# A change to a kernel

A Trainium2 kernel in raw Bass. Each change is traced through the code before it is run; then its result is given, and at the end why.

## The inputs

From the reference program:

~~~python
kernel_name = 'mk_gnn_resnorm_d4_gnn_r8_03eb74'
~~~

The reference program's inputs, by name, type and shape:

~~~text
x: float32 [1250, 1024]
src: int32 [21250]
dst: int32 [21250]
edge_type_8: int32 [21250]
L0_gnn_W: float32 [1024, 1024]
L0_gnn_b: float32 [1024]
L1_gnn_W_self0: float32 [1024, 1024]
L1_gnn_W_neigh0: float32 [1024, 1024]
L1_gnn_b0: float32 [1024]
L1_gnn_W_self1: float32 [1024, 1024]
L1_gnn_W_neigh1: float32 [1024, 1024]
L1_gnn_b1: float32 [1024]
L2_gnn_rms_w: float32 [1024]
L2_gnn_W_down: float32 [1024, 256]
L2_gnn_Wl: float32 [256, 256]
L2_gnn_Wr: float32 [256, 256]
L2_gnn_att: float32 [4, 64]
L2_gnn_W_up: float32 [256, 1024]
L3_gnn_weight: float32 [8, 1024, 1024]
L3_gnn_root: float32 [1024, 1024]
L3_gnn_bias: float32 [1024]
L3_gnn_w_gate: float32 [2048, 1024]
L3_gnn_b_gate: float32 [1024]
~~~

## The kernel

This version passes the check below. Parts that the changes do not touch are left out, as marked.

~~~python
from contextlib import ExitStack
import concourse.bass as bass
from concourse import mybir
F32 = mybir.dt.float32
F32R = mybir.dt.float32r
F16 = mybir.dt.float16
I32 = mybir.dt.int32
ALU = mybir.AluOpType
ACT = mybir.ActivationFunctionType
AX = mybir.AxisListType
N = 1250
D = 1024
NT = 10
EP = 125
ET = 170
NREL = 8
ROWS = [128] * 9 + [98]
HW = [640, 610]
HC = [[(0, 384), (384, 256)], [(0, 384), (384, 226)]]
CH = [(0, 418), (418, 416), (834, 416)]
TPAD = 1280
RPAD = 10240
LN_EPS = 1e-5
RMS_EPS = 1e-6
NEG = -3.0e38
XS = 1024.0
KB = 1024
BASE = 16512
class Sem:
    def __init__(self, h):
        self.h = h
        self.n = 0
class Queue:
    def __init__(self):
        self.items = []
        self.seen = {}
    def wait(self, tok):
        sem, v = tok
        if v > self.seen.get(sem, 0):
            self.seen[sem] = v
            self.items.append(lambda e: e.wait_ge(sem.h, v))
    def put(self, fn, deps, sem, k):
        last = {}
        for s, v in deps:
            last[s] = max(v, last.get(s, 0))
        for t in last.items():
            self.wait(t)
        if sem is None:
            self.items.append(fn)
            return None
        sem.n += k
        self.items.append(lambda e: fn(e).then_inc(sem.h, k))
        return (sem, sem.n)
    def run(self, e):
        for f in self.items:
            f(e)
def program(nc, x, xt, src, dst, ety, w0, b0, ws0, wn0, bb0, ws1, wn1, bb1, rmsw, wdown, wl, wr, att, wup,
            wrel, root, bias, wgate, bgate, out):
    ctx = ExitStack()
    with ctx:
        def sem(name):
            return Sem(ctx.enter_context(nc.semaphore(name)))
        def at(name, shape, dt, kb):
            return nc.alloc_sbuf_tensor_at(name, shape, dt, offset=BASE + int(kb * KB))
        def dram(name, shape):
            return nc.dram_tensor(name, shape, F32, kind="Internal").ap()
        T0 = [dram(f"T0_{i}", (TPAD, N)) for i in range(3)]
        TR = dram("TR", (RPAD, N))
        EM = dram("EM", (TPAD, N * 4))
        X1 = dram("X1", (N, D))
        X2 = dram("X2", (N, D))
        HD = dram("HD", (N, D))
        ZD = dram("ZD", (N, D))
        XL = dram("XL", (N, 256))
        XR = dram("XR", (N, 256))
        PE, DV, AC, PL, SP = Queue(), Queue(), Queue(), Queue(), Queue()
        P, V, A, G = sem("P"), sem("V"), sem("A"), sem("G")
        dmas = []
        def dsem(name):
            s = sem(name)
            dmas.append(s)
            return s
        def pe(fn, *deps):
            return PE.put(fn, deps, P, 1)
        def dv(fn, *deps, chain=True):
            if chain:
                DV.wait((V, V.n))
            return DV.put(fn, deps, V, 1)
        def ac(fn, *deps):
            return AC.put(fn, deps, A, 1)
        def pl(fn, *deps):
            return PL.put(fn, deps, G, 1)
        def dma(q, s, o, i, *deps, scattered=False):
            return q.put(lambda e: e.dma_start(o, i, allow_slow_non_contiguous=scattered), deps, s, 16)
        def barrier(also=()):
            for q in (PE, DV, AC, SP):
                for s in (P, V, A, *bar_dmas, *also):
                    q.wait((s, s.n))
        banks = [ctx.enter_context(nc.psum_tensor(f"ps{i}", [128, 512], F32)) for i in range(8)]
        free = [[] for _ in range(8)]
        turn = [0]
        def bank(n=8):
            b = turn[0] % n
            turn[0] += 1
            return b, banks[b]
        def mm(b, ap, pairs, *deps):
            for t in (*free[b], *deps):
                PE.wait(t)
            n = len(pairs)
            for q, (l, r) in enumerate(pairs):
                f = (lambda e, l=l, r=r, q=q: e.matmul(ap, l, r, start=(q == 0), stop=(q == n - 1)))
                tok = PE.put(f, (), P if q == n - 1 else None, 1)
            return tok
        ident = at("ident", [128, 128], F32, 0)
        lmask = at("lmask", [128, 128], F32, 0.5)
        zero = at("zero", [128, 250], F32, 1)
        neg = at("neg", [128, 250], F32, 2)
        bc = at("bc", [128, D], F32, 3)
        ei = at("ei", [EP, 3, ET], I32, 7)
        cnt = at("cnt", [EP, 2, ET], F32, 9)
        adr = at("adr", [EP, 2, ET], I32, 10.375)
        ef = at("ef", [EP, 3, ET], F32, 11.75)
        key = at("key", [EP, 2, ET], F32, 13.75)
        dup = at("dup", [EP, 2, ET], F32, 15.125)
        eqj = at("eqj", [EP, 2, 125], F32, 16.5)
        tt = [at(f"tt{i}", [128, 256], F32, 11.75 + i) for i in range(5)]
        trash_i = at("trash_i", [128, 2], I32, 17.5)
        trash = at("trash", [128, 2], F32, 17.53125)
        onesr = at("onesr", [128, 2], F32R, 17.5625)
        onesf = at("onesf", [128, 2], F32, 17.59375)
        rw = at("rw", [128, 8], F32, 17.625)
        brel = at("brel", [128, 8], F32, 17.65625)
        bg = at("bg", [128, 8], F32, 17.6875)
        ident16 = at("ident16", [128, 128], F16, 17.71875)
        deg = at("deg", [128, 10], F32, 17.96875)
        dis = at("dis", [128, 10], F32, 18.03125)
        dinv = at("dinv", [128, 10], F32, 18.09375)
        rms = at("rms", [128, 10], F32, 18.15625)
        t10 = at("t10", [128, 10], F32, 18.21875)
        mvb = at("mvb", [128, NT, 2], F32, 18.28125)
        rsd = at("rsd", [128, NT], F32, 18.375)
        vpe = at("vpe", [128, NT], F32, 18.4375)
        nmr = at("nmr", [128, NT], F32, 18.5)
        stb = at("stb", [128, NT, 4, 6], F32, 18.5625)
        O = 19.5
        g_zero = pl(lambda e: e.memset(zero[:, :], 0.0))
        g_neg = pl(lambda e: e.memset(neg[:, :], NEG))
        g0 = pl(lambda e: e.memset(ident[:, :], 0.0))
        g1 = pl(lambda e: e.memset(lmask[:, :], 1.0))
        pl(lambda e: e.affine_select(out=ident[:, :], in_=ident[:, :], compare_op=ALU.not_equal, fill=1.0, base=0,
                                     pattern=[[-1, 128]], channel_multiplier=1), g0)
        pl(lambda e: e.affine_select(out=lmask[:, :], in_=lmask[:, :], compare_op=ALU.is_gt, fill=0.0, base=0,
                                     pattern=[[-1, 128]], channel_multiplier=1), g1)
        pl(lambda e: e.iota(trash_i[:, 0:1], pattern=[[0, 1]], base=N * N, channel_multiplier=1))
        pl(lambda e: e.iota(trash_i[:, 1:2], pattern=[[0, 1]], base=NREL * N * N, channel_multiplier=1))
        g_const = pl(lambda e: e.memset(onesf[:, :], 1.0))
        def fill(s, table, value, r0, r1, *deps):
            n = (r1 - r0) // 128 * (table.shape[1] // 250)
            return dma(SP, s, table[r0:r1, :].rearrange("(p a) (b f) -> p (a b) f", p=128, f=250),
                       value[:, None, :].broadcast_to([128, n, 250]), *deps)
        s_e = dsem("s_e")
        for n, a in enumerate((src, dst, ety)):
            t_e = dma(SP, s_e, ei[:, n, :], a.rearrange("(p t) -> p t", t=ET))
        s_z0 = [dsem(f"s_z0{i}") for i in range(3)]
        t_z0 = []
        for i in range(3):
            t_z0.append(fill(s_z0[i], T0[i], zero, 0, TPAD, *(t_z0[-1:] or [g_zero])))
        s_w0 = dsem("s_w0")
        wt = at("wt", [128, 8, D], F32, O + 40)
        xin = at("xin", [128, 8, N], F32, O + 72)
        dma(SP, s_w0, xin[:, :, :], xt, t_z0[2])
        t_w0 = dma(SP, s_w0, wt[:, :, :], w0)
        s_bc = dsem("s_bc")
        t_b = dma(SP, s_bc, bc[:, :], b0.rearrange("(a n) -> a n", a=1).broadcast_to([128, D]))
        s_z1 = dsem("s_z1")
        for c in range(4):
            fill(s_z1, TR, zero, 1280 * c, 1280 * c + 1280, t_w0)
        t_ef = dv(lambda e: e.tensor_copy(ef[:, :, :], ei[:, :, :]), t_e)
        dv(lambda e: e.tensor_copy(trash[:, :], trash_i[:, :]), g_const, chain=False)
        dv(lambda e: e.tensor_copy(ident16[:, :], ident[:, :]), chain=False)
        dv(lambda e: e.tensor_copy(onesr[:, :], onesf[:, :]), chain=False)
        dv(lambda e: e.scalar_tensor_tensor(out=key[:, 0, :], in0=ef[:, 1, :], scalar=float(N), in1=ef[:, 0, :],
                                            op0=ALU.mult, op1=ALU.add))
        dv(lambda e: e.scalar_tensor_tensor(out=key[:, 1, :], in0=ef[:, 2, :], scalar=float(N), in1=ef[:, 0, :],
                                            op0=ALU.mult, op1=ALU.add))
        t_key = dv(lambda e: e.scalar_tensor_tensor(out=key[:, 1, :], in0=key[:, 1, :], scalar=float(N),
                                                    in1=ef[:, 1, :], op0=ALU.mult, op1=ALU.add))
        t_adr = {}
        def dedupe(w, t0, n):
            for g in range(t0, t0 + n, 4):
                ts = list(range(g, min(g + 4, t0 + n)))
                b, ps = bank()
                for t in free[b]:
                    PE.wait(t)
                for m, t in enumerate(ts):
                    tok = mm(b, ps[0:EP, 125 * m:125 * m + 125],
                             [(key[:, w, t:t + 1].broadcast_to([EP, EP]), ident[0:EP, 0:EP])], t_key, g_const)
                for m, t in enumerate(ts):
                    pv = ps[0:EP, 125 * m:125 * m + 125]
                    dv(lambda e, pv=pv, t=t: e.tensor_scalar(
                        out=eqj[:, 0, :], in0=pv, scalar1=key[:, w, t:t + 1], scalar2=0.0, op0=ALU.is_equal,
                        op1=ALU.add, accum_out=cnt[:, w, t:t + 1]), tok)
                    last = dv(lambda e, pv=pv, t=t: e.scalar_tensor_tensor(
                        out=eqj[:, 1, :], in0=pv, scalar=key[:, w, t:t + 1], in1=lmask[0:EP, 0:125],
                        op0=ALU.is_equal, op1=ALU.mult, accum_out=dup[:, w, t:t + 1]))
                free[b] = [last]
                yield
            s = slice(t0, t0 + n)
            dv(lambda e: e.tensor_scalar(out=dup[:, w, s], in0=dup[:, w, s], scalar1=1.0, scalar2=None, op0=ALU.min))
            dv(lambda e: e.tensor_scalar(out=ef[:, w, s], in0=key[:, w, s], scalar1=trash[0:EP, w:w + 1],
                                         scalar2=-1.0, op0=ALU.subtract, op1=ALU.mult))
            dv(lambda e: e.tensor_tensor(ef[:, w, s], ef[:, w, s], dup[:, w, s], ALU.mult))
            tok = dv(lambda e: e.tensor_tensor(adr[:, w, s], ef[:, w, s], key[:, w, s], ALU.add))
            for t in range(t0, t0 + n):
                t_adr[w, t] = tok
        for q in range(10):
            for _ in dedupe(0, 17 * q, 17):
                pass
        def scatter(s, table, w, t, bound, *deps):
            flat = table.rearrange("a b -> (a b)").rearrange("(c d) -> c d", d=1)
            return PL.put(lambda e: e.indirect_dma_start(
                out=flat, out_offset=bass.IndirectOffsetOnAxis(ap=adr[:, w, t:t + 1], axis=0),
                in_=cnt[:, w, t:t + 1], in_offset=None, bounds_check=bound, oob_is_err=True, compute_op=ALU.add),
                deps, s, 16)
        s_t0 = [dsem(f"s_t0{i}") for i in range(3)]
        order = ([0] * 9 + [0, 1] * 9 + [1, 2, 0] * ET)[:ET]
        for t, n in enumerate(order):
            s = s_t0[n]
            scatter(s, T0[n], 0, t, TPAD * N - 1, t_z0[n], (s, s.n), t_adr[0, t])
        t_t0 = [(s, s.n) for s in s_t0]
        bar_dmas = []
# ... lines 232 to 234 left out
        for i in range(NT):
            r = ROWS[i]
            for j in range(2):
                b, ps = bank()
                tok = mm(b, ps[0:r, :], [(xin[:, k, 128 * i:128 * i + r], wt[:, k, 512 * j:512 * j + 512])
                                         for k in range(8)], t_w0)
                free[b] = [dv(lambda e, i=i, j=j, r=r, ps=ps: e.tensor_tensor(
                    yraw[0:r, i, 512 * j:512 * j + 512], ps[0:r, :], bc[0:r, 512 * j:512 * j + 512], ALU.add),
# ... lines 243 to 245 left out
        for _ in more:
            pass
        bp = at("bp", [128, NT, N], F32R, O + 137)
        slab = [at(f"slab{i}", [128, N], F32, O + 111.5 + 5 * i) for i in range(5)]
        s_sl = [dsem(f"s_sl{i}") for i in range(5)]
        used = [[] for _ in range(5)]
        bd, psd = bank()
        t_ones = dv(lambda e: e.memset(deg[:, :], 1.0))
        for k in range(NT):
            r = ROWS[k]
            sl = [(3 * k + n) % 5 for n in range(3)]
            toks = [dma(SP, s_sl[a], slab[a][0:r, :], T0[n][128 * k:128 * k + r, :], t_t0[n], *used[a])
                    for n, a in enumerate(sl)]
            t0 = dv(lambda e, sl=sl, r=r: e.tensor_tensor(slab[sl[0]][0:r, :], slab[sl[0]][0:r, :], slab[sl[1]][0:r, :],
                                                          ALU.add), *toks[0:2], chain=False)
            t1 = dv(lambda e, sl=sl, r=r, k=k: e.scalar_tensor_tensor(
                out=bp[0:r, k, :], in0=slab[sl[0]][0:r, :], scalar=1.0, in1=slab[sl[2]][0:r, :], op0=ALU.mult,
                op1=ALU.add, accum_out=dinv[0:r, k:k + 1]), t0, toks[2], t_ones, chain=False)
            used[sl[1]] = [t0]
            used[sl[0]] = used[sl[2]] = [t1]
            t_bp = dv(lambda e, r=r, k=k: e.tensor_tensor(
                bp[0:r, k, 128 * k:128 * k + r], bp[0:r, k, 128 * k:128 * k + r].bitcast(F32), ident[0:r, 0:r], ALU.add))
        for i in range(NT):
            t_d = mm(bd, psd[0:ROWS[i], 2 * i:2 * i + 2],
                     [(bp[0:ROWS[k], k, 128 * i:128 * i + ROWS[i]], onesr[0:ROWS[k], :]) for k in range(NT)], t_bp)
        for c in range(4, 8):
            t_z1 = fill(s_z1, TR, zero, 1280 * c, 1280 * c + 1280)
        s_tr = dsem("s_tr")
        for t in range(ET):
            scatter(s_tr, TR, 1, t, RPAD * N - 1, t_z1, (s_tr, s_tr.n), t_adr[1, t])
        t_tr = (s_tr, s_tr.n)
        pv = psd[:, 0:20].rearrange("p (i c) -> p i c", c=2)
        dv(lambda e: e.tensor_copy(deg[:, 0:9], pv[:, 0:9, 0]), t_d)
        free[bd] = [dv(lambda e: e.tensor_copy(deg[0:98, 9:10], pv[0:98, 9:10, 0]))]
        def rsqrt(y, v, t, deps=()):
            s = ac(lambda e: e.activation(y, v, ACT.Sqrt), (V, V.n), *deps)
            dv(lambda e: e.reciprocal(y, y), s)
            dv(lambda e: e.tensor_tensor(t, v, y, ALU.mult))
            dv(lambda e: e.tensor_tensor(t, t, y, ALU.mult))
            dv(lambda e: e.tensor_scalar(out=t, in0=t, scalar1=-0.5, scalar2=1.5, op0=ALU.mult, op1=ALU.add))
            return dv(lambda e: e.tensor_tensor(y, y, t, ALU.mult))
        def stats(i, j, v, deps):
            return dv(lambda e: e.bn_stats(stb[0:ROWS[i], i, j, :], v), *deps, chain=False)
        def aggregate(i, n):
            r = ROWS[i]
            return dv(lambda e: e.bn_aggr(mvb[0:r, i, :], stb[0:r, i, 0:n, :].rearrange("p a b -> p (a b)")))
        def rstd(i0, i1):
            dv(lambda e: e.tensor_scalar(out=vpe[:, i0:i1], in0=mvb[:, i0:i1, 1], scalar1=LN_EPS, scalar2=None, op0=ALU.add))
            rsqrt(rsd[:, i0:i1], vpe[:, i0:i1], nmr[:, i0:i1])
            return dv(lambda e: e.scalar_tensor_tensor(out=nmr[:, i0:i1], in0=mvb[:, i0:i1, 0], scalar=-1.0,
                                                       in1=rsd[:, i0:i1], op0=ALU.mult, op1=ALU.mult))
# ... lines 297 to 300 left out
        for i in range(NT):
            r = ROWS[i]
            t1 = ac(lambda e, i=i, r=r: e.mul(yhi[0:r, i, :], yraw[0:r, i, :], dis[0:r, i:i + 1]), t_dis)
            t_y.append(dv(lambda e, i=i, r=r: e.scalar_tensor_tensor(
                out=ylo[0:r, i, :], in0=yraw[0:r, i, :], scalar=dis[0:r, i:i + 1], in1=yhi[0:r, i, :].bitcast(F32),
# ... lines 306 to 313 left out
        am = at("am", [128, NT, N], F32R, O + 78.5)
        zt = [at(f"zt{i}", [128, D], F32, kb) for i, kb in enumerate((3, 11.75, O + 128, O + 132))]
        s_xr = [dsem(f"s_xr{i}") for i in range(4)]
        s_xo = [dsem(f"s_xo{i}") for i in range(4)]
        def transpose_rows(i, tile, deps, split):
            r = ROWS[i]
            for h in range(2):
                b, ps = bank()
                for t in (*free[b], *deps):
                    PE.wait(t)
                for m in range(4):
                    k = 4 * h + m
                    f = (lambda e, k=k, m=m, ps=ps: e.transpose(
                        ps[:, 128 * m:128 * m + r], tile[0:r, 128 * k:128 * k + 128], ident[0:r, 0:r]))
                    tok = PE.put(f, (), P if m == 3 else None, 1)
                pv = ps[:, :].rearrange("p (m c) -> p m c", m=4)[:, :, 0:r]
                s = (slice(None), slice(4 * h, 4 * h + 4), slice(128 * i, 128 * i + r))
                if split:
                    t = ac(lambda e, pv=pv, s=s: e.activation(xth[s], pv, ACT.Copy), tok)
                    free[b] = [dv(lambda e, pv=pv, s=s: e.tensor_tensor(xtl[s], pv, xth[s].bitcast(F32), ALU.subtract),
                                  t, chain=False)]
                else:
                    free[b] = [ac(lambda e, pv=pv, s=s: e.activation(xT[s], pv, ACT.Copy), tok)]
            return tok
        def turn_counts(d):
            r = ROWS[d]
            for g in range(3):
# ... lines 341 to 344 left out
                for m, k in enumerate(ks):
                    f = (lambda e, m=m, k=k, ps=ps: e.transpose(
                        ps[0:ROWS[k], 128 * m:128 * m + r], bp[0:r, d, 128 * k:128 * k + ROWS[k]].bitcast(F32),
                        ident[0:r, 0:r]))
                    tok = PE.put(f, (), P if k == ks[-1] else None, 1)
                for k0, n, rk in ((4 * g, 4, 128),) if g < 2 else ((8, 1, 128), (9, 1, 98)):
                    pv = ps[0:rk, :].rearrange("p (m c) -> p m c", m=4)[:, k0 - 4 * g:k0 - 4 * g + n, 0:r]
                    o = am[0:rk, k0:k0 + n, 128 * d:128 * d + r]
                    if g == 1:
                        t = dv(lambda e, pv=pv, o=o: e.tensor_copy(o, pv), tok, chain=False)
                    else:
                        t = ac(lambda e, pv=pv, o=o: e.activation(o, pv, ACT.Copy), tok)
                    if k0 <= d < k0 + n:
                        blk = am[0:r, d, 128 * d:128 * d + r]
                        dv(lambda e: e.tensor_tensor(blk, blk.bitcast(F32), ident[0:r, 0:r], ALU.subtract), t, chain=False)
                free[b] = [t]
            return tok
        used = [[t_bp] for _ in range(4)]
        t_n = {}
        def turn_x1(i):
            used[i % 4].append(transpose_rows(i, zt[i % 4], [t_n[i]], i >= 8))
        for i in range(NT):
            r, a = ROWS[i], i % 4
            t_x = dma(SP, s_xr[a], zt[a][0:r, :], x[128 * i:128 * i + r, :], *used[a])
            for j in range(2):
                b, ps = bank()
                c = slice(512 * j, 512 * j + 512)
                tok = mm(b, ps[0:r, :], [(bp[0:ROWS[k], k, 128 * i:128 * i + r], y[0:ROWS[k], k, c])
                                         for k in range(NT) for y in (yhi, ylo)], t_y[9])
                free[b] = [dv(lambda e, i=i, r=r, a=a, c=c, ps=ps: e.scalar_tensor_tensor(
                    out=zt[a][0:r, c], in0=ps[0:r, :], scalar=dis[0:r, i:i + 1], in1=zt[a][0:r, c],
                    op0=ALU.mult, op1=ALU.add), tok, t_x, chain=False)]
                stats(i, j, zt[a][0:r, c], free[b])
            aggregate(i, 2)
            t_rs = rstd(i, i + 1)
            t_n[i] = ac(lambda e, i=i, r=r, a=a: e.activation(
                zt[a][0:r, :], zt[a][0:r, :], ACT.Identity, scale=rsd[0:r, i:i + 1], bias=nmr[0:r, i:i + 1]), t_rs)
            used[a] = [dma(AC, s_xo[a], X1[128 * i:128 * i + r, :], zt[a][0:r, :], t_n[i])]
            if i > 0:
                turn_x1(i - 1)
        t_bp_read = {}
        turn_x1(9)
        for d in (8, 9, 2, 3, 4, 5, 6, 7, 0, 1):
            t_bp_read[d] = turn_counts(d)
        t_x1 = (P, P.n)
        hhi = at("hhi", [128, NT, 256], F32R, O + 127.5)
        hlo = at("hlo", [128, NT, 256], F32R, O + 137.5)
        wb = [at(f"wb{i}", [128, 2, 8, 256], F32R, O + 147.5 + 16 * i) for i in range(2)]
        wp = [at(f"wp{i}", [128, 8, 128], F32, O + 179.5 + 4 * i) for i in range(2)]
        s_wp = [dsem(f"s_wp{i}") for i in range(2)]
        s_ho = [dsem(f"s_ho{i}") for i in range(5)]
        s_tx = [dsem(f"s_tx{i}") for i in range(5)]
        wp_used = [[t_bp_read[9]], [t_bp_read[9]]]
        wb_used = [[t_bp_read[5]], [t_bp_read[7]]]
        tt_used = [[] for _ in range(5)]
        wturn, tturn = [0], [0]
        def load_w(w, q, n):
            for m in range(2):
                a = wturn[0] % 2
                wturn[0] += 1
                t0 = dma(SP, s_wp[a], wp[a][:, :, :], w[2 * q + m], *wp_used[a])
                c = slice(128 * m, 128 * m + 128)
                t1 = ac(lambda e, a=a, c=c: e.activation(wb[n][:, 0, :, c], wp[a][:, :, :], ACT.Copy), t0, *wb_used[n])
                t2 = dv(lambda e, a=a, c=c: e.tensor_tensor(wb[n][:, 1, :, c], wp[a][:, :, :],
                                                            wb[n][:, 0, :, c].bitcast(F32), ALU.subtract), t1, chain=False)
                wp_used[a] = [t2]
            return t2
        def three(i, n):
            s = slice(128 * i, 128 * i + ROWS[i])
            return [p for k in range(8) for p in ((xth[:, k, s], wb[n][:, 0, k, :]), (xth[:, k, s], wb[n][:, 1, k, :]),
                                                  (xtl[:, k, s], wb[n][:, 0, k, :]))]
        def sage(ws, wn, t_n, ready, finish):
            t_xi = {0: ready(0)}
            for q in range(4):
                for i in range(NT):
                    r = ROWS[i]
                    if q == 0 and i + 1 < NT:
                        t_xi[i + 1] = ready(i + 1)
                    b, ps = bank()
                    tok = mm(b, ps[0:r, 0:256], three(i, 0), *t_n, *t_xi[i])
                    t1 = ac(lambda e, i=i, r=r, ps=ps: e.activation(hhi[0:r, i, :], ps[0:r, 0:256], ACT.Copy), tok)
                    t_h = dv(lambda e, i=i, r=r, ps=ps: e.tensor_tensor(
                        hlo[0:r, i, :], ps[0:r, 0:256], hhi[0:r, i, :].bitcast(F32), ALU.subtract), t1, chain=False)
                    free[b] = [t_h]
                    if q == 0 and i == 8:
                        t_s = [load_w(ws, 0, 1)]
                wb_used[0] = [tok]
                for i in range(NT):
                    r = ROWS[i]
                    b, ps = bank()
                    mm(b, ps[0:r, 0:256], three(i, 1), *t_s)
                    tok = mm(b, ps[0:r, 256:512], [(am[0:ROWS[k], k, 128 * i:128 * i + r], h[0:ROWS[k], k, :])
                                                   for k in range(NT) for h in (hhi, hlo)], t_h, (A, t_am_a), (V, t_am_v))
                    wb_used[1] = [tok]
                    free[b] = [finish(q, i, r, ps, tok)]
                    if i == 3 and q < 3:
                        t_n = [load_w(wn, q + 1, 0)]
                if q < 3:
                    t_s = [load_w(ws, q + 1, 1)]
        def load_bias(v, *deps):
            return dma(SP, s_bc, bc[:, :], v.rearrange("(a n) -> a n", a=1).broadcast_to([128, D]), *deps)
        t_am_a, t_am_v = A.n, V.n
        first = [load_w(wn0, 0, 0)]
        stores = [(s, s.n) for s in s_xo]
        for q in (DV, AC, SP):
            for t in stores:
                q.wait(t)
        t_b = load_bias(bb0, t_x1)
        s_em = dsem("s_em")
        for c in range(2):
            t_em = fill(s_em, EM, neg, 640 * c, 640 * c + 640, g_neg)
        def split_x1(i):
            if i >= 8:
                return [(A, t_am_a), (V, t_am_v)]
            s = (slice(None), slice(None), slice(128 * i, 128 * i + 128))
            t = ac(lambda e: e.activation(xth[s], xT[s], ACT.Copy))
            return [dv(lambda e: e.tensor_tensor(xtl[s], xT[s], xth[s].bitcast(F32), ALU.subtract), t, chain=False)]
        t_hd = {}
        def finish_inner(q, i, r, ps, tok):
            a = tturn[0] % 5
            tturn[0] += 1
            cq = slice(256 * q, 256 * q + 256)
            t = dv(lambda e: e.tensor_tensor(tt[a][0:r, :], ps[0:r, 0:256], bc[0:r, cq], ALU.add),
                   tok, t_b, *tt_used[a], chain=False)
            last = dv(lambda e: e.scalar_tensor_tensor(
                out=tt[a][0:r, :], in0=ps[0:r, 256:512], scalar=dinv[0:r, i:i + 1], in1=tt[a][0:r, :],
                op0=ALU.mult, op1=ALU.add), t, chain=False)
            t = ac(lambda e: e.activation(tt[a][0:r, :], tt[a][0:r, :], ACT.Relu), last)
            t_st = dma(AC, s_ho[a], HD[128 * i:128 * i + r, cq], tt[a][0:r, :], t)
            t_hd.setdefault(i, []).append(t_st)
            tt_used[a] = [t_st]
            return last
        sage(ws0, wn0, first, split_x1, finish_inner)
        NL = 4
        lt = [at(f"lt{i}", [128, D], F32, O + 163.5 + 4 * i) for i in range(NL)]
        s_lt = [dsem(f"s_lt{i}") for i in range(NL)]
        lt_used = [[(P, P.n)] for _ in range(NL)]
        t_lt = {}
        def load_h(i):
            r, a = ROWS[i], i % NL
            t_lt[i] = dma(SP, s_lt[a], lt[a][0:r, :], HD[128 * i:128 * i + r, :], *lt_used[a], *t_hd[i])
        first = [load_w(wn1, 0, 0)]
        t_b = load_bias(bb1, (V, V.n))
        for i in range(NL):
            load_h(i)
        def turn_h(i):
            lt_used[i % NL] = wb_used[1] = [transpose_rows(i, lt[i % NL], [t_lt[i]], True)]
            if i + NL < NT:
                load_h(i + NL)
            return [(A, A.n), (V, V.n)]
        zl = [at(f"zl{i}", [128, D], F32, kb) for i, kb in enumerate(
            (11.75, O + 147.5, O + 151.5, O + 155.5, O + 159.5, O + 179.5, O + 183.5))]
        NZ = len(zl)
        s_zl = [dsem(f"s_zl{i}") for i in range(NZ)]
        s_x2 = [dsem(f"s_x2{i}") for i in range(NZ)]
        t_zl, t_x2, z_rows = {}, {}, {}
        t3 = [at("t31", [128, 256], F32, 1), at("t32", [128, 256], F32, 2), tt[4]]
        def finish_outer(q, i, r, ps, tok):
            cq = slice(256 * q, 256 * q + 256)
            if q == 3 and i == 0:
                slots = [*tt_used[0], *tt_used[1], *tt_used[2], *tt_used[3]], *[wb_used[0]] * 4, *[wp_used[0] + wp_used[1]] * 2
                for m in range(NZ):
                    rm = ROWS[m]
# ... lines 508 to 531 left out
        def norm_x2(i, t):
            r, a = ROWS[i], i % NZ
            t_x2[i] = ac(lambda e: e.activation(zl[a][0:r, :], zl[a][0:r, :], ACT.Identity, scale=rsd[0:r, i:i + 1],
                                                bias=nmr[0:r, i:i + 1]), t_rs[i], *t)
            t_st[i] = dma(AC, s_x2[a], X2[128 * i:128 * i + r, :], zl[a][0:r, :], t_x2[i])
# ... lines 537 to 540 left out
        xlx = at("xlx", [128, NT, 4, 65], F32, O + 150)
# ... lines 542 to 596 left out
        def logits(z, tmp, tgt, m, xa, xb, *deps):
            pr = z.shape[0]
            dv(lambda e: e.tensor_tensor(z, xa, xb, ALU.add), *deps, chain=False)
            dv(lambda e: e.scalar_tensor_tensor(out=tmp.rearrange("p m f -> p (m f)"), in0=z.rearrange("p m f -> p (m f)"),
                                                scalar=0.2, in1=z.rearrange("p m f -> p (m f)"), op0=ALU.mult,
                                                op1=ALU.max))
            dv(lambda e: e.tensor_tensor(z, tmp, atb[0:pr, None, :].broadcast_to([pr, m, 256]), ALU.mult))
            return dv(lambda e: e.tensor_reduce(out=tgt, in_=z.rearrange("p m (h d) -> p (m h) d", h=4), axis=AX.X,
                                                op=ALU.add))
# ... lines 606 to 613 left out
        NB = 5
        gl = [at(f"gl{i}", [EP, NB, 256], F32, O + 40 + 5 * i) for i in range(2)]
        gr = [at(f"gr{i}", [EP, NB, 256], F32, O + 50 + 5 * i) for i in range(2)]
        ee = at("ee", [EP, ET, 4], F32, O + 60)
        s_g = [dsem(f"s_g{i}") for i in range(2)]
        s_sc = dsem("s_sc")
        t_ee = {}
        used = [[], []]
        LAG = 8
        def put_logits(t):
            PL.put(lambda e: e.indirect_dma_start(
                out=diag, out_offset=bass.IndirectOffsetOnAxis(ap=adr[:, 0, t:t + 1], axis=0),
                in_=ee[:, t, :], in_offset=None, bounds_check=TPAD * N - 1, oob_is_err=True),
                (t_ee[t], t_dg, (s_sc, s_sc.n)), s_sc, 16)
        for t in range(ET):
            a, m = (t // NB) % 2, t % NB
            for buf, tab, row in ((gl, XL, 0), (gr, XR, 1)):
                tok = PL.put(lambda e, buf=buf, tab=tab, row=row, a=a, m=m, t=t: e.indirect_dma_start(
                    out=buf[a][:, m, :], out_offset=None, in_=tab,
                    in_offset=bass.IndirectOffsetOnAxis(ap=ei[:, row, t:t + 1], axis=0)),
                    (t_xl, *used[a]), s_g[a], 16)
            if m == NB - 1:
                last = logits(gl[a][:, :, :], gr[a][:, :, :],
                              ee[:, t - NB + 1:t + 1, :].rearrange("p m h -> p (m h)"), NB,
                              gl[a][:, :, :], gr[a][:, :, :], tok)
                used[a] = [last]
                for q in range(t - NB + 1, t + 1):
                    t_ee[q] = last
            if t >= LAG:
                put_logits(t - LAG)
        for t in range(ET - LAG, ET):
            put_logits(t)
        t_sc = (s_sc, s_sc.n)
        for k in range(NT):
            rk = ROWS[k]
            blk = (lambda k=k, rk=rk: am[0:rk, k, 128 * k:128 * k + rk])
            t_am = dv(lambda e, blk=blk, rk=rk: e.tensor_tensor(blk(), blk().bitcast(F32), ident[0:rk, 0:rk],
                                                                ALU.add), chain=False)
        bar_dmas = [s_wd, s_xl, s_ed, *s_g]
        barrier()
        eb = [at(f"eb{i}", [128, N, 4], F32, O + 19.75 * i) for i in range(2)]
        pb = [at(f"pb{i}", [128, N], F32, O + 40 + 4.90625 * i) for i in range(6)]
        NPT = 11
        pt = [at(f"pt{i}", [128, 4, 128], F32, O + 128 + 2 * i) for i in range(NPT)]
        gn = at("gn", [128, NT, 256], F32, O + 160.25)
        gT = at("gT", [128, 2, N], F32, O + 170.25)
        wu = at("wu", [128, 2, D], F32, O + 180.25)
        mx = at("mx", [128, 2, 4], F32, O + 69.5)
        rd = at("rd", [128, 2, 4], F32, O + 69.5625)
        s_eb = [dsem(f"s_eb{i}") for i in range(2)]
        t_wu = dma(SP, s_wd, wu[:, :, :], wup.rearrange("(k p) n -> p k n", p=128))
        t_exp, t_eb, eb_used, t_max = {}, {}, [[], []], {}
        pt_used = [[] for _ in range(NPT)]
        pb_used = [[] for _ in range(6)]
        pturn = [0]
        parts_of, t_sum, t_gn = {}, {}, {}
        def load_logits(i):
            r, a = ROWS[i], i % 2
            t_eb[i] = dma(SP, s_eb[a], eb[a][0:r, :, :], EM[128 * i:128 * i + r, :].rearrange("p (s h) -> p s h", h=4),
                          t_sc, *eb_used[a])
        def maxima(i, h):
            r, a = ROWS[i], i % 2
            t_max[i, h] = dv(lambda e: e.tensor_reduce(
                out=mx[0:r, a, h:h + 1], in_=eb[a][0:r, :, h], axis=AX.X, op=ALU.max, negate=True),
                t_eb[i], *eb_used[a], chain=False)
        def exponentials(i, h):
            r, a, n = ROWS[i], i % 2, (4 * i + h) % 6
            t_exp[i, h] = ac(lambda e: e.activation(pb[n][0:r, :], eb[a][0:r, :, h], ACT.Exp, bias=mx[0:r, a, h:h + 1]),
                             t_max[i, h], *pb_used[n])
            if h == 3:
                eb_used[a] = [t_exp[i, h]]
        def turn_over(i, h):
            r, s = ROWS[i], (4 * i + h) % 6
            parts_of[i, h] = []
            for g in range(3):
                ks = list(range(4 * g, min(4 * g + 4, NT)))
                b, ps = bank(6)
                for t in (*free[b], t_exp[i, h]):
                    PE.wait(t)
                for m, k in enumerate(ks):
                    f = (lambda e, m=m, k=k, ps=ps: e.transpose(
                        ps[0:ROWS[k], 128 * m:128 * m + r], pb[s][0:r, 128 * k:128 * k + ROWS[k]], ident[0:r, 0:r]))
                    tok = PE.put(f, (), P if k == ks[-1] else None, 1)
                n = pturn[0] % NPT
                pturn[0] += 1
                for kk, rk in ([(ks, 128)] if g < 2 else [(ks[0:1], 128), (ks[1:2], 98)]):
                    m0 = kk[0] - ks[0]
                    pv = ps[0:rk, :].rearrange("p (m c) -> p m c", m=4)[:, m0:m0 + len(kk), 0:r]
                    last = dv(lambda e, n=n, kk=kk, rk=rk, m0=m0, pv=pv: e.tensor_tensor(
                        pt[n][0:rk, m0:m0 + len(kk), 0:r], pv,
                        am[0:rk, kk[0]:kk[0] + len(kk), 128 * i:128 * i + r].bitcast(F32), ALU.mult),
                        tok, t_am, *pt_used[n], chain=False)
                free[b] = [last]
                parts_of[i, h] += [(n, k, m, last) for m, k in enumerate(ks)]
            pb_used[s] = [tok]
        def weighted_sum(i, h):
            r, b = ROWS[i], 6 + i % 2
            prs = parts_of[i, h]
            tok = mm(b, banks[b][0:r, 65 * h:65 * h + 65],
                     [(pt[n][0:ROWS[k], m, 0:r], xlx[0:ROWS[k], k, h, :]) for n, k, m, _ in prs], prs[-1][3])
            for n, _, _, _ in prs:
                pt_used[n] = [tok]
            t_sum[i] = tok
        def normalise(i):
            r, a, b = ROWS[i], i % 2, 6 + i % 2
            pv = banks[b][0:r, 0:260].rearrange("p (h c) -> p h c", h=4)
            dv(lambda e: e.tensor_scalar(out=rd[0:r, a, :], in0=pv[:, :, 64], scalar1=1e-16, scalar2=None, op0=ALU.add),
               t_sum[i], chain=False)
            dv(lambda e: e.reciprocal(rd[0:r, a, :], rd[0:r, a, :]))
            t_gn[i] = dv(lambda e: e.tensor_tensor(
                gn[0:r, i, :].rearrange("p (h d) -> p h d", h=4), pv[:, :, 0:64],
                rd[0:r, a, :, None].broadcast_to([r, 4, 64]), ALU.mult))
            free[b] = [t_gn[i]]
        def turn_back(i):
            r = ROWS[i]
            b, ps = bank(6)
            for t in (*free[b], t_gn[i]):
                PE.wait(t)
            for k in range(2):
                f = (lambda e, k=k: e.transpose(
                    ps[:, 128 * k:128 * k + r], gn[0:r, i, 128 * k:128 * k + 128], ident[0:r, 0:r]))
                tok = PE.put(f, (), P if k == 1 else None, 1)
            free[b] = [ac(lambda e: e.activation(
                gT[:, :, 128 * i:128 * i + r], ps[:, 0:256].rearrange("p (k c) -> p k c", k=2)[:, :, 0:r], ACT.Copy), tok)]
        load_logits(0)
        load_logits(1)
# ... lines 740 to 791 left out
        def load_counts(n, k):
            (h, rel), q, rk = halves[n], (NT * n + k) % 4, ROWS[k]
            w = HW[h]
            t0 = dma(SP, s_ar[q], ar[q][0:rk, 0:w], TR[rel * N + 128 * k:rel * N + 128 * k + rk, 640 * h:640 * h + w],
                     t_tr, *ar_used[q])
            t = ac(lambda e: e.activation(a16[n % 2][0:rk, k, 0:w], ar[q][0:rk, 0:w], ACT.Copy), t0, t_pad, *a_free[n % 2])
            ar_used[q] = [t]
            return t
# ... lines 800 to 804 left out
        def w_load(n):
            if n < len(wlist):
                t_raw[n] = dma(SP, s_wq[n % 3], wraw[n % 3][:, :, :], wlist[n], *raw_used[n % 3])
        def w_hi(n):
            if n < len(wlist):
                t_hi[n] = ac(lambda e: e.activation(whl[n % 3][:, 0, :, :], wraw[n % 3][:, :, :], ACT.Copy),
                             t_raw[n], *whl_used[n % 3])
        def w_lo(n):
            if n < len(wlist):
                t_w[n] = dv(lambda e: e.tensor_tensor(whl[n % 3][:, 1, :, :], wraw[n % 3][:, :, :],
                                                      whl[n % 3][:, 0, :, :].bitcast(F32), ALU.subtract),
                            t_hi[n], chain=False)
                raw_used[n % 3] = [t_w[n]]
# ... lines 818 to 843 left out
        def split_m(f, c, o0, cn, src_ap, *deps):
            t = ac(lambda e: e.activation(mh[:, f, o0:o0 + cn], src_ap, ACT.Copy), *deps)
            t = dv(lambda e: e.tensor_tensor(ml[:, f, o0:o0 + cn], src_ap, mh[:, f, o0:o0 + cn].bitcast(F32),
                                             ALU.subtract), t, chain=False)
            t_m[c] = [t]
            return t
# ... lines 850 to 873 left out
        def add_scaled(rel):
            def evac(o, c, c0, o0, cn, b, ps, tok):
                q = tmp_n[0] % 3
                tmp_n[0] += 1
                t = dv(lambda e: e.tensor_tensor(tmp[q][:, 0:cn], ps[:, 0:cn], ib[:, o0:o0 + cn], ALU.mult), tok, chain=False)
                free[b] = [t]
                if rel == 0:
                    dv(lambda e: e.tensor_scalar(out=acc[:, o, c0:c0 + cn], in0=tmp[q][:, 0:cn], scalar1=brel[:, o:o + 1],
                                                 scalar2=None, op0=ALU.add), t, t_br, t_x3)
                else:
                    dv(lambda e: e.tensor_tensor(acc[:, o, c0:c0 + cn], tmp[q][:, 0:cn], acc[:, o, c0:c0 + cn], ALU.add), t)
            return evac
        def total_counts(n, t):
            return dv(lambda e: e.tensor_reduce(out=asum[:, 0:HW[halves[n][0]]],
                                                in_=a16[n % 2][:, :, 0:HW[halves[n][0]]].rearrange("p k d -> p d k"),
                                                axis=AX.X, op=ALU.add), t)
# ... lines 890 to 918 left out
        def x_turned(o, tiles, ps):
            for m, i in enumerate(tiles):
                r = ROWS[i]
                for q, x in enumerate((xh, xo)):
                    PE.items.append(lambda e, m=m, i=i, r=r, q=q, x=x: e.matmul(
                        ps[:, 128 * m:128 * m + r], x[0:r, i, 128 * o:128 * o + 128], ident16[0:r, 0:r],
                        start=(q == 0), stop=(q == 1))) if (m, q) != (len(tiles) - 1, 1) else None
            return PE.put(lambda e: e.matmul(ps[:, 128 * m:128 * m + r], x[0:r, i, 128 * o:128 * o + 128],
                                             ident16[0:r, 0:r], start=False, stop=True), (), P, 1)
# ... lines 928 to 936 left out
            def add_root(o, c, c0, o0, cn, b, ps, tok):
                free[b] = [dv(lambda e: e.scalar_tensor_tensor(
                    out=acc[:, o, c0:c0 + cn], in0=ps[:, 0:cn], scalar=1.0 / XS, in1=acc[:, o, c0:c0 + cn],
                    op0=ALU.mult, op1=ALU.add), tok)]
                t_acc[o, c] = free[b][0]
            def keep_zx(o, c, c0, o0, cn, b, ps, tok):
                free[b] = [dv(lambda e: e.tensor_scalar(
                    out=zx[:, o, o0:o0 + cn], in0=ps[:, 0:cn], scalar1=1.0 / XS, scalar2=bg[:, o:o + 1],
                    op0=ALU.mult, op1=ALU.add), tok, *t_out, t_br, chain=False)]
# ... lines 946 to 1003 left out
        def _(e):
            SP.run(e)
        @block.tensor
        def _(e):
            PE.run(e)
        @block.vector
        def _(e):
            DV.run(e)
        @block.scalar
        def _(e):
            AC.run(e)
        @block.gpsimd
        def _(e):
            PL.run(e)
def diag_logits(dv, zg, zh, ed, atb, xlx, xrn, i0, i1, r, dep):
    for i in range(i0, i1):
        dv(lambda e, i=i: e.tensor_tensor(zg[0:r, i, :].rearrange("p (h d) -> p h d", h=4), xlx[0:r, i, :, 0:64],
                                          xrn[0:r, i, :].rearrange("p (h d) -> p h d", h=4), ALU.add), dep)
        dv(lambda e, i=i: e.scalar_tensor_tensor(out=zh[0:r, i, :], in0=zg[0:r, i, :], scalar=0.2, in1=zg[0:r, i, :],
                                                 op0=ALU.mult, op1=ALU.max))
        dv(lambda e, i=i: e.tensor_tensor(zg[0:r, i, :], zh[0:r, i, :], atb[0:r, :], ALU.mult))
        t = dv(lambda e, i=i: e.tensor_reduce(out=ed[0:r, i, :], in_=zg[0:r, i, :].rearrange("p (h d) -> p h d", h=4),
                                              axis=AX.X, op=ALU.add))
    return t
_INS = ["x", "x_t", "src", "dst", "edge_type_8", "L0_gnn_W", "L0_gnn_b", "L1_gnn_W_self0", "L1_gnn_W_neigh0", "L1_gnn_b0",
        "L1_gnn_W_self1", "L1_gnn_W_neigh1", "L1_gnn_b1", "L2_gnn_rms_w", "L2_gnn_W_down", "L2_gnn_Wl", "L2_gnn_Wr",
        "L2_gnn_att", "L2_gnn_W_up", "L3_gnn_weight", "L3_gnn_root", "L3_gnn_bias", "L3_gnn_w_gate", "L3_gnn_b_gate"]
_TILED = ("L1_gnn_W_self0", "L1_gnn_W_neigh0", "L1_gnn_W_self1", "L1_gnn_W_neigh1", "L3_gnn_weight", "L3_gnn_root", "L3_gnn_w_gate")
def kernel(**inputs):
# ... lines 1033 to 1037 left out
    for name in _INS:
# ... lines 1039 to 1046 left out
        args.append(nc.dram_tensor(f"in_{name}", a.shape, mybir.dt.from_np(a.dtype), kind="ExternalInput").ap())
    args.append(nc.dram_tensor("out_0", (N, D), F32, kind="ExternalOutput").ap())
# ... lines 1049 to 1052 left out
~~~

## The check

Each version is built for the chip and then run in the instruction-level simulator with its race detector on. The run must end, and the outputs must be finite and agree with the reference within bounds. A version can fail by a data race, a semaphore race, a deadlock, NaN or inf, wrong values, a read of memory that it has not written, or a refusal by the build. The simulator fills memory that was never written with NaN and refuses most reads of bytes that still belong to an earlier tile.

## Change 1, to the kernel above

~~~diff
--- before.py
+++ after.py
@@ -71,6 +71,7 @@
         X2 = dram("X2", (N, D))
         HD = dram("HD", (N, D))
         ZD = dram("ZD", (N, D))
+        BD = dram("BD", (N, N))
         XL = dram("XL", (N, 256))
         XR = dram("XR", (N, 256))
         PE, DV, AC, PL, SP = Queue(), Queue(), Queue(), Queue(), Queue()
@@ -122,7 +123,6 @@
         ef = at("ef", [EP, 3, ET], F32, 11.75)
         key = at("key", [EP, 2, ET], F32, 13.75)
         dup = at("dup", [EP, 2, ET], F32, 15.125)
-        eqj = at("eqj", [EP, 2, 125], F32, 16.5)
         tt = [at(f"tt{i}", [128, 256], F32, 11.75 + i) for i in range(5)]
         trash_i = at("trash_i", [128, 2], I32, 17.5)
         trash = at("trash", [128, 2], F32, 17.53125)
@@ -143,6 +143,7 @@
         nmr = at("nmr", [128, NT], F32, 18.5)
         stb = at("stb", [128, NT, 4, 6], F32, 18.5625)
         O = 19.5
+        eqj = at("eqj", [EP, 8, 125], F16, O + 186.25)
         g_zero = pl(lambda e: e.memset(zero[:, :], 0.0))
         g_neg = pl(lambda e: e.memset(neg[:, :], NEG))
         g0 = pl(lambda e: e.memset(ident[:, :], 0.0))
@@ -173,8 +174,6 @@
         s_bc = dsem("s_bc")
         t_b = dma(SP, s_bc, bc[:, :], b0.rearrange("(a n) -> a n", a=1).broadcast_to([128, D]))
         s_z1 = dsem("s_z1")
-        for c in range(4):
-            fill(s_z1, TR, zero, 1280 * c, 1280 * c + 1280, t_w0)
         t_ef = dv(lambda e: e.tensor_copy(ef[:, :, :], ei[:, :, :]), t_e)
         dv(lambda e: e.tensor_copy(trash[:, :], trash_i[:, :]), g_const, chain=False)
         dv(lambda e: e.tensor_copy(ident16[:, :], ident[:, :]), chain=False)
@@ -186,6 +185,8 @@
         t_key = dv(lambda e: e.scalar_tensor_tensor(out=key[:, 1, :], in0=key[:, 1, :], scalar=float(N),
                                                     in1=ef[:, 1, :], op0=ALU.mult, op1=ALU.add))
         t_adr = {}
+        eq_used = [() for _ in range(8)]
+        eq_turn = [0]
         def dedupe(w, t0, n):
             for g in range(t0, t0 + n, 4):
                 ts = list(range(g, min(g + 4, t0 + n)))
@@ -197,12 +198,15 @@
                              [(key[:, w, t:t + 1].broadcast_to([EP, EP]), ident[0:EP, 0:EP])], t_key, g_const)
                 for m, t in enumerate(ts):
                     pv = ps[0:EP, 125 * m:125 * m + 125]
-                    dv(lambda e, pv=pv, t=t: e.tensor_scalar(
-                        out=eqj[:, 0, :], in0=pv, scalar1=key[:, w, t:t + 1], scalar2=0.0, op0=ALU.is_equal,
-                        op1=ALU.add, accum_out=cnt[:, w, t:t + 1]), tok)
-                    last = dv(lambda e, pv=pv, t=t: e.scalar_tensor_tensor(
-                        out=eqj[:, 1, :], in0=pv, scalar=key[:, w, t:t + 1], in1=lmask[0:EP, 0:125],
-                        op0=ALU.is_equal, op1=ALU.mult, accum_out=dup[:, w, t:t + 1]))
+                    j = eq_turn[0] % 8
+                    eq_turn[0] += 2
+                    eq_used[j] = (dv(lambda e, pv=pv, t=t, j=j: e.tensor_scalar(
+                        out=eqj[:, j, :], in0=pv, scalar1=key[:, w, t:t + 1], scalar2=0.0, op0=ALU.is_equal,
+                        op1=ALU.add, accum_out=cnt[:, w, t:t + 1]), tok, *eq_used[j], chain=False),)
+                    last = dv(lambda e, pv=pv, t=t, j=j: e.scalar_tensor_tensor(
+                        out=eqj[:, j + 1, :], in0=pv, scalar=key[:, w, t:t + 1], in1=lmask[0:EP, 0:125],
+                        op0=ALU.is_equal, op1=ALU.mult, accum_out=dup[:, w, t:t + 1]), *eq_used[j + 1], chain=False)
+                    eq_used[j + 1] = (last,)
                 free[b] = [last]
                 yield
             s = slice(t0, t0 + n)
@@ -268,12 +272,9 @@
         for i in range(NT):
             t_d = mm(bd, psd[0:ROWS[i], 2 * i:2 * i + 2],
                      [(bp[0:ROWS[k], k, 128 * i:128 * i + ROWS[i]], onesr[0:ROWS[k], :]) for k in range(NT)], t_bp)
-        for c in range(4, 8):
-            t_z1 = fill(s_z1, TR, zero, 1280 * c, 1280 * c + 1280)
-        s_tr = dsem("s_tr")
-        for t in range(ET):
-            scatter(s_tr, TR, 1, t, RPAD * N - 1, t_z1, (s_tr, s_tr.n), t_adr[1, t])
-        t_tr = (s_tr, s_tr.n)
+        s_bd = dsem("s_bd")
+        for k in range(NT):
+            t_bd = dma(SP, s_bd, BD[128 * k:128 * k + ROWS[k], :], bp[0:ROWS[k], k, :].bitcast(F32), t_bp)
         pv = psd[:, 0:20].rearrange("p (i c) -> p i c", c=2)
         dv(lambda e: e.tensor_copy(deg[:, 0:9], pv[:, 0:9, 0]), t_d)
         free[bd] = [dv(lambda e: e.tensor_copy(deg[0:98, 9:10], pv[0:98, 9:10, 0]))]
@@ -361,11 +362,24 @@
             return tok
         used = [[t_bp] for _ in range(4)]
         t_n = {}
+        def fill_counts(n):
+            for c in filled:
+                t = fill(s_z1, TR, zero, 640 * c, 640 * c + 640)
+                n -= 1
+                if n == 0:
+                    break
+            return t
+        filled = iter(range(16))
+        def load_x(i):
+            r, a = ROWS[i], i % 4
+            t_xr[i] = dma(SP, s_xr[a], zt[a][0:r, :], x[128 * i:128 * i + r, :], *used[a])
+        t_xr = {}
+        for i in range(4):
+            load_x(i)
         def turn_x1(i):
             used[i % 4].append(transpose_rows(i, zt[i % 4], [t_n[i]], i >= 8))
         for i in range(NT):
             r, a = ROWS[i], i % 4
-            t_x = dma(SP, s_xr[a], zt[a][0:r, :], x[128 * i:128 * i + r, :], *used[a])
             for j in range(2):
                 b, ps = bank()
                 c = slice(512 * j, 512 * j + 512)
@@ -373,15 +387,18 @@
                                          for k in range(NT) for y in (yhi, ylo)], t_y[9])
                 free[b] = [dv(lambda e, i=i, r=r, a=a, c=c, ps=ps: e.scalar_tensor_tensor(
                     out=zt[a][0:r, c], in0=ps[0:r, :], scalar=dis[0:r, i:i + 1], in1=zt[a][0:r, c],
-                    op0=ALU.mult, op1=ALU.add), tok, t_x, chain=False)]
+                    op0=ALU.mult, op1=ALU.add), tok, t_xr[i], chain=False)]
                 stats(i, j, zt[a][0:r, c], free[b])
             aggregate(i, 2)
             t_rs = rstd(i, i + 1)
             t_n[i] = ac(lambda e, i=i, r=r, a=a: e.activation(
                 zt[a][0:r, :], zt[a][0:r, :], ACT.Identity, scale=rsd[0:r, i:i + 1], bias=nmr[0:r, i:i + 1]), t_rs)
             used[a] = [dma(AC, s_xo[a], X1[128 * i:128 * i + r, :], zt[a][0:r, :], t_n[i])]
+            t_z1 = fill_counts(2 if i < 4 else 1)
             if i > 0:
                 turn_x1(i - 1)
+                if i + 3 < NT:
+                    load_x(i + 3)
         t_bp_read = {}
         turn_x1(9)
         for d in (8, 9, 2, 3, 4, 5, 6, 7, 0, 1):
@@ -394,8 +411,8 @@
         s_wp = [dsem(f"s_wp{i}") for i in range(2)]
         s_ho = [dsem(f"s_ho{i}") for i in range(5)]
         s_tx = [dsem(f"s_tx{i}") for i in range(5)]
-        wp_used = [[t_bp_read[9]], [t_bp_read[9]]]
-        wb_used = [[t_bp_read[5]], [t_bp_read[7]]]
+        wp_used = [[t_bp_read[9], t_bd], [t_bp_read[9], t_bd]]
+        wb_used = [[t_bp_read[5], t_bd], [t_bp_read[7], t_bd]]
         tt_used = [[] for _ in range(5)]
         wturn, tturn = [0], [0]
         def load_w(w, q, n):
@@ -447,12 +464,15 @@
         first = [load_w(wn0, 0, 0)]
         stores = [(s, s.n) for s in s_xo]
         for q in (DV, AC, SP):
-            for t in stores:
+            for t in (*stores, t_bd):
                 q.wait(t)
         t_b = load_bias(bb0, t_x1)
+        t_z1 = fill_counts(2)
+        s_tr = dsem("s_tr")
+        for t in range(ET):
+            scatter(s_tr, TR, 1, t, RPAD * N - 1, t_z1, (s_tr, s_tr.n), t_adr[1, t])
+        t_tr = (s_tr, s_tr.n)
         s_em = dsem("s_em")
-        for c in range(2):
-            t_em = fill(s_em, EM, neg, 640 * c, 640 * c + 640, g_neg)
         def split_x1(i):
             if i >= 8:
                 return [(A, t_am_a), (V, t_am_v)]
@@ -464,6 +484,9 @@
             a = tturn[0] % 5
             tturn[0] += 1
             cq = slice(256 * q, 256 * q + 256)
+            if q > 0 and i in (1, 4, 7):
+                c = 3 * q - 3 + i // 3
+                fill(s_em, EM, neg, 128 * c, 128 * c + 128, g_neg)
             t = dv(lambda e: e.tensor_tensor(tt[a][0:r, :], ps[0:r, 0:256], bc[0:r, cq], ALU.add),
                    tok, t_b, *tt_used[a], chain=False)
             last = dv(lambda e: e.scalar_tensor_tensor(
@@ -475,6 +498,7 @@
             tt_used[a] = [t_st]
             return last
         sage(ws0, wn0, first, split_x1, finish_inner)
+        t_em = fill(s_em, EM, neg, 1152, 1280)
         NL = 4
         lt = [at(f"lt{i}", [128, D], F32, O + 163.5 + 4 * i) for i in range(NL)]
         s_lt = [dsem(f"s_lt{i}") for i in range(NL)]
@@ -644,11 +668,6 @@
         for t in range(ET - LAG, ET):
             put_logits(t)
         t_sc = (s_sc, s_sc.n)
-        for k in range(NT):
-            rk = ROWS[k]
-            blk = (lambda k=k, rk=rk: am[0:rk, k, 128 * k:128 * k + rk])
-            t_am = dv(lambda e, blk=blk, rk=rk: e.tensor_tensor(blk(), blk().bitcast(F32), ident[0:rk, 0:rk],
-                                                                ALU.add), chain=False)
         bar_dmas = [s_wd, s_xl, s_ed, *s_g]
         barrier()
         eb = [at(f"eb{i}", [128, N, 4], F32, O + 19.75 * i) for i in range(2)]
@@ -671,6 +690,10 @@
             r, a = ROWS[i], i % 2
             t_eb[i] = dma(SP, s_eb[a], eb[a][0:r, :, :], EM[128 * i:128 * i + r, :].rearrange("p (s h) -> p s h", h=4),
                           t_sc, *eb_used[a])
+            t_nb[i] = dma(SP, s_nb[a], nb[a][0:r, :], BD[128 * i:128 * i + r, :], *nb_used[a])
+        nb = [at(f"nb{i}", [128, N], F32, 1 + 5 * i) for i in range(2)]
+        s_nb = [dsem(f"s_nb{i}") for i in range(2)]
+        t_nb, nb_used = {}, [[], []]
         def maxima(i, h):
             r, a = ROWS[i], i % 2
             t_max[i, h] = dv(lambda e: e.tensor_reduce(
@@ -678,10 +701,13 @@
                 t_eb[i], *eb_used[a], chain=False)
         def exponentials(i, h):
             r, a, n = ROWS[i], i % 2, (4 * i + h) % 6
-            t_exp[i, h] = ac(lambda e: e.activation(pb[n][0:r, :], eb[a][0:r, :, h], ACT.Exp, bias=mx[0:r, a, h:h + 1]),
-                             t_max[i, h], *pb_used[n])
+            t = ac(lambda e: e.activation(pb[n][0:r, :], eb[a][0:r, :, h], ACT.Exp, bias=mx[0:r, a, h:h + 1]),
+                   t_max[i, h], *pb_used[n])
             if h == 3:
-                eb_used[a] = [t_exp[i, h]]
+                eb_used[a] = [t]
+            t_exp[i, h] = pl(lambda e: e.tensor_tensor(pb[n][0:r, :], pb[n][0:r, :], nb[a][0:r, :], ALU.mult), t, t_nb[i])
+            if h == 3:
+                nb_used[a] = [t_exp[i, h]]
         def turn_over(i, h):
             r, s = ROWS[i], (4 * i + h) % 6
             parts_of[i, h] = []
@@ -699,10 +725,11 @@
                 for kk, rk in ([(ks, 128)] if g < 2 else [(ks[0:1], 128), (ks[1:2], 98)]):
                     m0 = kk[0] - ks[0]
                     pv = ps[0:rk, :].rearrange("p (m c) -> p m c", m=4)[:, m0:m0 + len(kk), 0:r]
-                    last = dv(lambda e, n=n, kk=kk, rk=rk, m0=m0, pv=pv: e.tensor_tensor(
-                        pt[n][0:rk, m0:m0 + len(kk), 0:r], pv,
-                        am[0:rk, kk[0]:kk[0] + len(kk), 128 * i:128 * i + r].bitcast(F32), ALU.mult),
-                        tok, t_am, *pt_used[n], chain=False)
+                    o = pt[n][0:rk, m0:m0 + len(kk), 0:r]
+                    if g == 1:
+                        last = ac(lambda e, o=o, pv=pv: e.activation(o, pv, ACT.Copy), tok, *pt_used[n])
+                    else:
+                        last = dv(lambda e, o=o, pv=pv: e.tensor_copy(o, pv), tok, *pt_used[n], chain=False)
                 free[b] = [last]
                 parts_of[i, h] += [(n, k, m, last) for m, k in enumerate(ks)]
             pb_used[s] = [tok]
@@ -710,7 +737,7 @@
             r, b = ROWS[i], 6 + i % 2
             prs = parts_of[i, h]
             tok = mm(b, banks[b][0:r, 65 * h:65 * h + 65],
-                     [(pt[n][0:ROWS[k], m, 0:r], xlx[0:ROWS[k], k, h, :]) for n, k, m, _ in prs], prs[-1][3])
+                     [(pt[n][0:ROWS[k], m, 0:r], xlx[0:ROWS[k], k, h, :]) for n, k, m, _ in prs], *[p[3] for p in prs])
             for n, _, _, _ in prs:
                 pt_used[n] = [tok]
             t_sum[i] = tok
~~~

### Trace

1. Hunks in order.
 - New DRAM `BD` (N, N).
 - `eqj` leaves 16.5 and becomes [EP, 8, 125] F16 at O + 186.25.
 - The early TR fills go.
 - `dedupe` rotates four pairs of `eqj` rows with `chain=False`.
 - The later TR fills and TR scatters leave; ten `s_bd` DMAs copy `bp` to `BD`.
 - `fill_counts` and `load_x` are added; the x loads are prefetched.
 - `wp_used`, `wb_used` and the DV/AC/SP waits gain `t_bd`.
 - TR scatters follow the last fills; EM fills spread through `finish_inner`.
 - The add of `ident` into `am`, and with it `t_am`, goes.
 - `nb` tiles at 1 and 6 load from `BD`; a Pool multiply follows Exp.
 - `turn_over` becomes copies, g == 1 on ScalarE; `weighted_sum` waits on every part.

2. Space of `eqj`, in bytes: O + 186.25 = 205.75 KiB = 210688. Adding 2000 gives 212688, and BASE gives 229200, under 229376. `bp` ends at O + 137 + 48.83 = O + 185.83, below it. `wp[1]` (O + 183.5 to 187.5) overlaps `eqj`. Its first DMA waits `t_bp_read[9]`, a PE token later than matmuls that waited V past all dedupe work. F16 holds only 0 and 1, and `accum_out` is still F32.

3. Does dedupe lose a needed wait? The first op waits `tok`; PE waited `t_key` and `g_const`, so `key` and `lmask` are ordered through P. Turns give j = 0, 2, 4, 6, 0. On the fifth tile `*eq_used[0]` waits the first write and `*eq_used[1]` the matching second. `cnt` and `dup` columns differ per t. The following `dv(... dup ...)` is chained on V.n, so it sees all accumulator writes. That closes the Trainium skill's warning that the DRAIN after every DVE op does not protect a same-engine read after write.

4. TR fills. `filled` has 16 chunks of 640 rows: 2·4 + 6·1 = 14 in the loop, then 2, which makes 16, or 10240 rows. Each has 5·5 = 25 blocks of 250. `break` after n reaches 0 skips no chunk. The scatters wait `t_z1` at the full count of 256, so an intermediate value of the shared semaphore is never used. SP had already waited `g_zero`.

5. x loads. Rows 0 to 3 use slots 0 to 3 with `[t_bp]`, as before. At i = 1, `turn_x1(0)` appends the transpose token to `used[0]`, which holds the store, then `load_x(4)` waits both. At i = 6, row 9 goes to slot 1 after row 5. i = 7 loads nothing. Every `t_xr[i]` exists before use.

6. BD. The DMAs wait `t_bp`, after counts plus identity are in `bp`. Rows total 9·128 + 98 = 1250. Overwriters of `bp`: `hlo` at O + 137.5 comes after the DV wait on `t_bd`. `wb` is written by AC with `wb_used`, which holds `t_bd`, and by DV after that AC token. `wp` DMAs wait `t_bd`. BD reads sit on SP after SP waited `t_bd`, so the dependent DMA is ordered by completion and not by queue.

7. EM fills: q = 1 gives c = 0, 1, 2; q = 2 gives 3, 4, 5; q = 3 gives 6, 7, 8; the final fill takes 1152 to 1280. Each has 20 blocks. `t_em` is the total of 160. The waits by which `t31` and `t32` avoid `zero` and `neg` would be in `finish_outer`, partly left out; no guess is made.

8. Is the mask equal in value? `key[:,0]` is dst·N + src, so `bp` rows are dst, as in EM and `eb`. Before, `am` was the transpose of `bp` minus identity, plus identity again. The product taken before transposition is the same number. A missing edge has logit NEG, Exp gives 0, times 0 is 0. `am` without identity has no further printed reader.

9. Pool multiply: `pb` and `nb` are SBUF, so GpSimd may read them. It waits A and `t_nb`. PE transposes wait G through `t_exp`. AC reuses `pb` after `pb_used`, a P token. `eb_used` holds the Exp token and `nb_used` the Pool token; both are set at h == 3, and reloading `nb` waits on G.

10. `turn_over`: group 1 is one AC read of a whole bank, and `free[b]` holds its token. Groups 0 and 2 are DV. The matmul now waits all of `p[3]`, so AC parts are covered. `pt_used` is a PE token, which protects a slot that changes writer. Group 2 writes 128 rows for k = 8 and 98 for k = 9, exactly what is read. AC was in the barrier before first writing `pt`.

11. Who else owns 1 to 10.88 KiB? `nb[0]` covers bytes 1024 to 6024: `zero`, `neg`, `bc` and, on the bytes of `bc`, `zt[0]`. The printed readers of `bc` are DV, covered by `barrier()`; fills of `zero` finished before the scatters. `nb[1]` covers 6144 to 11144: the end of `bc` and of `zt[0]`, `ei`, `cnt`, and part of `adr[:,0]` (10624 to 11304). `ei` is read by gathers, in the barrier as `*s_g`. `adr[:,0]` is read by `put_logits`, and SP waits `t_sc` just before. The barrier does not need PL for these.

12. What of `cnt[:, 1, :]`, bytes 9896 to 10576? TR scatter t waits scatter t − 1, so 0 to 168 are complete before PL goes on. Scatter 169 reads bytes 10572 to 10576, inside `nb[1]`. `bar_dmas` names `s_wd, s_xl, s_ed, s_g`, not `s_tr`, and the printed SP wait on `t_tr` is in `load_counts`. After it the same Pool queue issues 340 gathers and 170 logit scatters, whose completions SP does wait on. The Trainium skill says a later descriptor's completion in one queue of one engine implies that earlier reads are finished, but nothing orders DMAs across engines. In time the read is very far back; as a strict order it is open on the printed lines. Earlier barriers with `also` may lie in the omitted ranges, so this stays a possible race.

13. Deadlock: PL waits `t_z1`, whose fills have no dependencies on PL. SP's EM fills wait only `g_neg`. `load_logits(0)` waits `t_sc`, issued before any Pool multiply. No cycle shows.

14. Weighing. Values, space, counts and liveness close. The riskiest new access is the `nb[1]` load over `cnt`. Its `adr` neighbour is closed by `t_sc`; the last TR scatter's read of `cnt` is closed only by later Pool-queue completions or an unseen wait. The forecast is a pass, with a data race as the main alternative.

Verdict before the run: it passes the check (chance of passing: 62 in 100).

### Result

The version passed the check.

## Why change 1 passed

A near version failed with a data race:

~~~text
RaceCondition: Single-core race (core 0)
WRITE(eqj_60) without proper synchronization with prior op WRITE(eqj_60) which is DVE instruction #8, but this WRITE is only synchronized with DVE instructions through #7.
Prior Instruction I-24083 : DVE TensorScalarPtr wait:S[P]>=4 out=[dt.float32@eqj_60_set:[[250, 125], [1, 125]], dt.float32@cnt_55_set:[[340, 125], [1, 1]]] in=[dt.float32@ps0_set:[[512, 125], [1, 125]], dt.float32@key_58_set:[[340, 125], [1, 1]], 0] op0=AluOpType.is_equal reverse0=False op1=AluOpType.add reverse1=False apply_transpose=False is_tensor_scalar_addr=False is_scalar_tensor_tensor=False is_tensor_tensor_scan=False negate_second_output=False  update:S[V]++1
[cut]
~~~

From that version to this one:

~~~diff
--- before.py
+++ after.py
@@ -124,5 +124,4 @@
         key = at("key", [EP, 2, ET], F32, 13.75)
         dup = at("dup", [EP, 2, ET], F32, 15.125)
-        eqj = at("eqj", [EP, 2, 125], F32, 16.5)
         tt = [at(f"tt{i}", [128, 256], F32, 11.75 + i) for i in range(5)]
         trash_i = at("trash_i", [128, 2], I32, 17.5)
@@ -145,4 +144,5 @@
         stb = at("stb", [128, NT, 4, 6], F32, 18.5625)
         O = 19.5
+        eqj = at("eqj", [EP, 8, 125], F16, O + 186.25)
         g_zero = pl(lambda e: e.memset(zero[:, :], 0.0))
         g_neg = pl(lambda e: e.memset(neg[:, :], NEG))
@@ -186,4 +186,6 @@
                                                     in1=ef[:, 1, :], op0=ALU.mult, op1=ALU.add))
         t_adr = {}
+        eq_used = [() for _ in range(8)]
+        eq_turn = [0]
         def dedupe(w, t0, n):
             for g in range(t0, t0 + n, 4):
@@ -197,10 +199,13 @@
                 for m, t in enumerate(ts):
                     pv = ps[0:EP, 125 * m:125 * m + 125]
-                    dv(lambda e, pv=pv, t=t: e.tensor_scalar(
-                        out=eqj[:, 0, :], in0=pv, scalar1=key[:, w, t:t + 1], scalar2=0.0, op0=ALU.is_equal,
-                        op1=ALU.add, accum_out=cnt[:, w, t:t + 1]), tok, chain=False)
-                    last = dv(lambda e, pv=pv, t=t: e.scalar_tensor_tensor(
-                        out=eqj[:, 1, :], in0=pv, scalar=key[:, w, t:t + 1], in1=lmask[0:EP, 0:125],
-                        op0=ALU.is_equal, op1=ALU.mult, accum_out=dup[:, w, t:t + 1]), chain=False)
+                    j = eq_turn[0] % 8
+                    eq_turn[0] += 2
+                    eq_used[j] = (dv(lambda e, pv=pv, t=t, j=j: e.tensor_scalar(
+                        out=eqj[:, j, :], in0=pv, scalar1=key[:, w, t:t + 1], scalar2=0.0, op0=ALU.is_equal,
+                        op1=ALU.add, accum_out=cnt[:, w, t:t + 1]), tok, *eq_used[j], chain=False),)
+                    last = dv(lambda e, pv=pv, t=t, j=j: e.scalar_tensor_tensor(
+                        out=eqj[:, j + 1, :], in0=pv, scalar=key[:, w, t:t + 1], in1=lmask[0:EP, 0:125],
+                        op0=ALU.is_equal, op1=ALU.mult, accum_out=dup[:, w, t:t + 1]), *eq_used[j + 1], chain=False)
+                    eq_used[j + 1] = (last,)
                 free[b] = [last]
                 yield
~~~

`eqj` is scratch that every tile of `dedupe` rewrites, and this version drops the chain wait on those writes. It holds because `j = eq_turn[0] % 8` gives four tiles the row pairs 0, 2, 4 and 6. The fifth tile, back at row 0, carries `*eq_used[0]`, and its second op carries `*eq_used[1]`. The operations after the loop in `dedupe` remain chained, so they see `cnt` and `dup` complete.

The near version has the same `chain=False` with rows 0 and 1 only and no token for reuse. Seven DVE operations up to `t_key` come first, so DVE #8 is the first tile's `tensor_scalar` into row 0. It waits `S[P]>=4`, the token of four matmuls that themselves waited `t_key`, which gives order only through #7. The next write of row 0, likely the second tile's `tensor_scalar`, adds no V wait, and the message reports just that pair of writes on `eqj_60`.

The deciding rule comes from the message: two writes of the same bytes on one DVE queue need synchronization (a wait or an explicit drain), not program order. No printed line reads `eqj`, so harm on a chip from this pair is unlikely (not run).

The trace in hindsight. The forecast was right. Step 3 decided it: the turn 0, 2, 4, 6, 0 and both `eq_used` waits recount correctly. The figures of steps 2, 4, 7, 11 and 12 also hold: an end at 229200, 16 fills giving 256, 160 for EM, and `cnt` bytes 10572 to 10576.

Step 13 is false in "whose fills have no dependencies on PL": SP earlier waits `g_zero` and `t_t0`, both Pool tokens. They are issued before the TR scatters, so no cycle follows.

Step 12 left out that every SWDGE completion is posted by all 16 engines as a strongly ordered write, which supports the order it held open. The pass settles that doubt for the checker only. Steps 7 and 12 touched left-out lines. Step 11 omitted `t31` and `t32`, which share bytes with `nb[0]`. Step 6's list of the overwriters of `bp` is incomplete: `hhi` runs from O + 127.5 to O + 137.5, so its last 512 bytes lie on the start of `bp`. AC writes `hhi`, and AC waits `t_bd` before that, so the conclusion stands.

To carry over. When the chain wait is taken off DVE operations that write shared scratch, follow the slot index to its first reuse and check that each reusing write waits the token of the earlier write to that slot, or has another wait or an explicit drain from which that write's completion follows, even if nothing reads it.
